# Haar-wavelet attention, layer norm and two-pass top-2 expert routing with gating

A Trainium2 kernel in raw Bass, and a series of changes to it. Each change is traced through the code, then its result is given.

The kernel loads 4096 tokens as 32 tiles of 128 rows into `x`, normalizes them in four groups of eight, and computes gate logits and Haar coefficients on TensorE. Tokens are scattered to per-expert regions in DRAM, and two passes over 39 expert tiles run the two-layer experts through rings of eight row buffers. Wavelet attention runs in eight steps of four tiles, some before, one between and some after the passes, and its result gates the final output. Each engine has its own hand-written instruction stream. Inside the block, only named semaphores order the streams: 16 per DMA, 1 per compute step, awaited by explicit `wait_ge`.

## The inputs

The reference program's inputs, by name, type and shape:

~~~text
L0_attn_query: float32 [16, 256, 128]
L0_attn_W_qkv: float32 [384, 128]
L0_attn_b_qkv: float32 [384]
L0_attn_W_out: float32 [128, 128]
L0_attn_b_out: float32 [128]
L0_attn_weight_q: float32 [16, 3, 8]
L0_attn_weight_v: float32 [16, 3, 8]
L0_ffn_gate_W: float32 [128, 8]
L0_ffn_gate_b: float32 [8]
L0_ffn_W1: float32 [8, 128, 256]
L0_ffn_b1: float32 [8, 256]
L0_ffn_W2: float32 [8, 256, 128]
L0_ffn_b2: float32 [8, 128]
L0_ffn_ln_gamma: float32 [128]
L0_ffn_ln_beta: float32 [128]
~~~

## The kernel

This version passes the check below. Parts that the changes do not touch are left out, as marked.

~~~python
from contextlib import ExitStack
import numpy as np
import concourse.bass as bass
from concourse import mybir
F32 = mybir.dt.float32
BF16 = mybir.dt.bfloat16
I32 = mybir.dt.int32
U32 = mybir.dt.uint32
ALU = mybir.AluOpType
ACT = mybir.ActivationFunctionType
AX_X = mybir.AxisListType.X
P = 128
E = 8
H = 256
TOKENS = 16 * 256
TILES = TOKENS // P
GT = 8
GROUPS = TILES // GT
ST = 4
STEPS = TILES // ST
K = 2
REG = TOKENS + P
ROWS = (E + 1) * REG
EXPERT_TILES = TILES - 1 + E
RING = 8
UNROLL = 8
NORM_V = (5, 2, 2, 2)
BEFORE = 4
BETWEEN = 5
WARM = (14, 4, 0)
POOL_GATES = (0, 2, 4)
GATE_N = 64
GATE_FROM = 6
LN_GROUPS = ((0, 1), (1, 2), (2, GROUPS))
PAIR = 2
TABLE = 48
W1_COLS = H + 2
ROW1 = P + 4
ROW2 = 2 * P + 2
NOWHERE = 1.0e6
EPS = 1e-5
C1 = 0.7071067811865476
def haar_matrix():
    c = np.float32(C1)
    m = np.zeros((P, P), np.float32)
    for k in range(P // 8):
        m[8 * k:8 * k + 8, k] = c * c * c
        m[8 * k:8 * k + 4, 16 + k] = c * c * c
        m[8 * k + 4:8 * k + 8, 16 + k] = -c * c * c
    for k in range(P // 4):
        m[4 * k:4 * k + 2, 32 + k] = c * c
        m[4 * k + 2:4 * k + 4, 32 + k] = -c * c
    for k in range(P // 2):
        m[2 * k, 64 + k] = c
        m[2 * k + 1, 64 + k] = -c
    return m
LEVELS = ((0, 16), (16, 32), (32, 64), (64, 128))
def consts():
    pad1 = np.zeros((P, ROW1), np.float32)
    pad1[:, P] = pad1[:, P + 3] = NOWHERE
    pad2 = np.zeros((P, ROW2), np.float32)
    pad2[:, 2 * P + 1] = NOWHERE
    p, t = np.arange(P), np.arange(TILES)
    line = np.concatenate([np.arange(E), np.tile(np.arange(E) * REG, K),
                           np.tril(np.ones((E, E))).ravel(), np.arange(EXPERT_TILES)]).astype(np.float32)
    square = {"identity": np.eye(P), "haar": haar_matrix(), "before": np.triu(np.ones((P, P)), 1),
              "tok": t[None, :] * P + p[:, None], "lines": np.tile(line, (P, 1))}
    return {"consts": np.concatenate([np.asarray(v, np.float32) for v in square.values()], axis=1),
            "haar_t": np.ascontiguousarray(haar_matrix().T), "pad1": pad1, "pad2": pad2}
def build(nc, io, out):
    ctx = ExitStack()
    with ctx:
        def sb(name, shape, dt=F32):
            return ctx.enter_context(nc.sbuf_tensor(name, shape, dt))
        def sem(name):
            return ctx.enter_context(nc.semaphore(name))
        rows1_dram = nc.dram_tensor("rows1", [ROWS, ROW1], F32).ap()
        rows2_dram = nc.dram_tensor("rows2", [ROWS, ROW2], F32).ap()
        z_dram = nc.dram_tensor("z_by_token", [TOKENS, P], F32).ap()
        b2_dram = nc.dram_tensor("b2_parts", [3, E, P], BF16).ap()
        wq, wv, wo = (sb(n, [P, P]) for n in ("wq", "wv", "wo"))
        vectors_bc = sb("vectors_bc", [P, 3 * P])
        bo_bc, gamma_bc, beta_bc = (vectors_bc[:, n * P:(n + 1) * P] for n in range(3))
        gw = sb("gw", [P, GATE_N])
        gb_bc = sb("gb_bc", [P, E])
        att_cols = sb("att_cols", [P, 8])
        att_scale = sb("att_scale", [P, 6])
        haar_t = sb("haar_t_sb", [P, P])
        before = sb("before_sb", [P, P], BF16)
        ones = sb("ones", [P, P], BF16)
        LINE = E + K * E + E * E + EXPERT_TILES
        consts_sb = sb("consts_sb", [P, 3 * P + TILES + LINE])
        ident, haar, before_f = (consts_sb[:, n * P:(n + 1) * P] for n in range(3))
        tok = consts_sb[:, 3 * P:3 * P + TILES]
        lines = consts_sb[:, 3 * P + TILES:]
        iota_e = lines[:, 0:E]
        region = lines[:, E:E + K * E]
        tril = lines[:, E + K * E:E + K * E + E * E]
        iota_t = lines[:, E + K * E + E * E:]
        pad1, pad2 = sb("pad1_sb", [P, ROW1]), sb("pad2_sb", [P, ROW2])
        eps_col = sb("eps_col", [P, 1])
        warm = sb("warm", [P, 1])
        w2 = sb("w2_sb", [P, E * 2 * P])
        w1_all = sb("w1_all", [P, E * W1_COLS])
        w1 = [sb(f"w1_{j}", [P, W1_COLS]) for j in range(2 * PAIR)]
        b2_row = sb("b2_row", [E, P])
        b2_rest = sb("b2_rest", [E, 2, P])
        b2_part = sb("b2_part", [E, 3, P], BF16)
        b2 = sb("b2_sb", [P, E * P], BF16)
        x = sb("x", [P, TILES * P])
        s = sb("s", [P, TILES * P])
        rows = [sb(f"rows_{b}", [P, GT, ROW1]) for b in range(GROUPS)]
        slot1 = [sb(f"slot1_{b}", [P, GT], I32) for b in range(GROUPS)]
        stats = sb("stats", [P, TILES, 6])
        moments = sb("moments", [P, TILES, 2])
        dev = sb("dev", [P, TILES])
        rstd = sb("rstd", [P, TILES])
        shift = sb("shift", [P, TILES])
        xt = [sb(f"xt_{u}", [P, ST * P]) for u in range(2)]
        hx = [sb(f"hx_{n}", [P, ST * P]) for n in range(STEPS)]
        logits = sb("logits", [P, GT, E])
        top = sb("top", [P, GT, 8])
        top_at = sb("top_at", [P, GT, 8], U32)
        onehot = sb("onehot", [P, GT, K, E], BF16)
        shifted = sb("shifted", [P, GT, E + 1])
        expd = sb("expd", [P, GT, E + 1])
        total = sb("total", [P, GT])
        places = sb("places", [P, GT, K * E])
        chosen = sb("chosen", [P, GT, K, E])
        slots = sb("slots", [P, GT, K])
        carry = sb("carry", [P, K * E])
        qw = [sb(f"qw_{b}", [P, ST * P]) for b in range(2)]
        prod = [sb(f"prod_{b}", [P, ST * P]) for b in range(2)]
        y_sb = [sb(f"y_sb_{b}", [P, ST * P]) for b in range(2)]
        counts = sb("counts", [1, K * E])
        counts_i = sb("counts_i", [1, K * E], I32)
        n_tiles = sb("n_tiles", [1, K * E])
        tri = sb("tri", [1, K, E, E])
        ends = sb("ends", [1, K, E])
        past = sb("past", [1, K, EXPERT_TILES, E])
        past_n = sb("past_n", [1, K, EXPERT_TILES, E])
        t_expert = sb("t_expert", [1, K, EXPERT_TILES])
        t_start = sb("t_start", [1, K, EXPERT_TILES])
        t_row = sb("t_row", [1, K, EXPERT_TILES])
        table_row = sb("table_row", [1, K * TABLE], I32)
        table_expert = sb("table_expert", [1, K * TABLE], I32)
# ... lines 147 to 159 left out
        bank = [ctx.enter_context(nc.psum_tensor(f"bank{i}", [P, 512], F32)) for i in range(8)]
        ps_x, ps_lg, ps_rk, ps_q, ps_v, ps_y, ps_s = bank[0:2], bank[2], bank[3], bank[4], bank[5], bank[6], bank[7]
        ps_t, ps_h, ps_o = bank[0:2], bank[2:4], bank[4:6]
        x_in = [sem(f"x_in_{g}") for g in range(GROUPS + 1)]
        const_in = sem("const_in")
        att_in = sem("att_in")
        late_in = sem("late_in")
        b_in = sem("b_in")
        zeroed = sem("zeroed")
        set_up = sem("set_up")
        b_parts = sem("b_parts")
# ... lines 171 to 235 left out
        def tail_order():
            gated_steps = 0
            for n in range(BETWEEN, STEPS + 1):
                yield "attention", n
                while n >= GATE_FROM and gated_steps < min(2 * (n - GATE_FROM + 1), n):
                    yield "gate", gated_steps
                    gated_steps += 1
            for n in range(gated_steps, STEPS):
                yield "gate", n
        z_in = [sem(f"z_in_{n}") for n in range(STEPS)]
        silu_done = sem("silu_done")
        gated = [sem(f"gated_{n}") for n in range(STEPS)]
        out_stored = sem("out_stored")
        query_v = io["query"].rearrange("b l d -> (b l) d").rearrange("(t p) d -> p t d", p=P)
        out_v = out.rearrange("b l d -> (b l) d").rearrange("(t p) d -> p t d", p=P)
        z_v = z_dram.rearrange("(t p) d -> p t d", p=P)
        def cols(ap, t, n=1):
            return ap[:, t * P:(t + n) * P]
        def by_tile(ap, n):
            return ap.rearrange("p (t c) -> p t c", t=n)
        def entries(eng, table, k, first, n):
            top = (E - 1) if table is table_expert else E * REG
            width = E if table is pad_at else TABLE
            _, values = nc.values_load_multi_w_load_instructions(
                table[0:1, bass.ds(first + k * width, n)], engines=[eng.engine], min_val=0, max_val=top,
                skip_runtime_bounds_check_because="VectorE clamps every entry to this range")
            return values
        def fill(eng, k, dst, pad, done):
            for at in entries(eng, pad_at, k, 0, E):
                eng.dma_start(dst[bass.ds(at, P), :], pad[:, :]).then_inc(done, 16)
        def tiles(eng, first, end, step, table=None, k=0, ahead=0):
            def turn(t0, i, n):
                loaded = []
                def entry(j):
                    if not loaded:
                        loaded.extend(entries(eng, table, k, t0 + ahead, n))
                    return loaded[j]
                for j in range(n):
                    step(t0 + j, i + (first + j) // RING, (first + j) % RING, lambda j=j: entry(j))
            loops = (end - first) // UNROLL
            with eng.Fori(0, loops) as i:
                turn(i * UNROLL + first, i * (UNROLL // RING), UNROLL)
            rest = first + loops * UNROLL
            if rest < end:
                turn(rest, loops * (UNROLL // RING), end - rest)
        def haar_beside(n):
            return {0: (GROUPS, GROUPS + 1), 1: (GROUPS + 2,), 2: (GROUPS + 3,)}.get(n, ())
        def gate_step(eng, n):
            eng.wait_ge(silu_done, n + 1)
            eng.wait_ge(s_sbuf, n + 1)
            eng.tensor_tensor(cols(z, n * ST, ST), cols(z, n * ST, ST), cols(s, n * ST, ST), ALU.mult)\
                .then_inc(gated[n], 1)
            eng.wait_ge(gated[n], 1)
            eng.tensor_tensor(cols(z, n * ST, ST), cols(z, n * ST, ST), cols(x, n * ST, ST), ALU.add)\
                .then_inc(gated[n], 1)
        block = ctx.enter_context(nc.Block())
        @block.sync
        def _(sp):
            for u in range(2):
                sp.dma_start(by_tile(cols(x, u * ST, ST), ST), query_v[:, u * ST:(u + 1) * ST, :]).then_inc(x_in[u], 16)
            for g in range(1, GROUPS):
                sp.dma_start(by_tile(cols(x, g * GT, GT), GT), query_v[:, g * GT:(g + 1) * GT, :])\
                    .then_inc(x_in[g + 1], 16)
            loads = [(wq[:, :], io["wq_t"]), (wv[:, :], io["wv_t"]), (wo[:, :], io["wo_t"]),
                     (haar_t[:, :], io["haar_t"]), (att_cols[:, :], io["att_cols"]),
                     (vectors_bc[:, :], io["vectors"].rearrange("(a n) -> a n", a=1).to_broadcast([P, 3 * P]))]
            for dst, src in loads:
                sp.dma_start(dst, src).then_inc(att_in, 16)
            sp.dma_start(b2_row[:, :], io["b2"]).then_inc(b_in, 16)
            late = [(w2[:, :].rearrange("p (e c d) -> p e c d", e=E, c=2),
                     io["w2"].rearrange("e (c p) d -> p e c d", p=P)),
                    (w1_all[:, :].rearrange("p (e h) -> p e h", e=E)[:, :, 0:H], io["w1"].rearrange("e p h -> p e h")),
                    (w1_all[:, :].rearrange("p (e h) -> p e h", e=E)[:, :, H:W1_COLS], io["b1"]),
                    (pad1[:, :], io["pad1"]), (pad2[:, :], io["pad2"])]
            for dst, src in late:
                sp.dma_start(dst, src).then_inc(late_in, 16)
            sp.wait_ge(late_in, 16 * 5)
            sp.dma_start(rows1_dram[E * REG:E * REG + P, :], pad1[:, :]).then_inc(pads1, 16)
            sp.dma_start(rows2_dram[E * REG:E * REG + P, :], pad2[:, :]).then_inc(pads2, 16)
            sp.wait_ge(b_parts, 5)
            for k in range(3):
                sp.dma_start(b2_dram[k], b2_part[:, k, :]).then_inc(b_stored, 16)
            sp.wait_ge(b_stored, 48)
            sp.wait_ge(zeroed, 1)
            sp.dma_start(b2[0:3, :], b2_dram.rearrange("k e n -> k (e n)")).then_inc(b_loaded, 16)
            sp.wait_ge(pads_known, 1)
            fill(sp, 0, rows1_dram, pad1, pads1)
            fill(sp, 1, rows2_dram, pad2, pads2)
            for ps in passes:
                src, width = (rows1_dram, ROW1) if ps.k == 0 else (rows2_dram, ROW2)
                def load_rows(t, turn, j, row):
                    sp.dma_start(row_in[j][:, 0:width], src[bass.ds(row, P), :]).then_inc(ps.rows_in[j], 16)
                sp.wait_ge(table_done, ps.k + 1)
                first = entries(sp, table_row, ps.k, 0, RING)
                if ps.k == 0:
                    for g in range(GROUPS):
                        sp.wait_ge(sent[g], 16 * GT)
                    sp.wait_ge(pads1, 16 * (E + 1))
                else:
                    for j in range(RING):
                        sp.wait_ge(passes[0].sent[j], 16 * len(range(j, EXPERT_TILES, RING)))
                    sp.wait_ge(pads2, 16 * (E + 1))
                    sp.wait_ge(passes[0].row_read, EXPERT_TILES)
                for t, row in enumerate(first):
                    load_rows(t, 0, t, row)
                def step(t, turn, j, row):
                    row = row()
                    sp.wait_ge(ps.row_read, t - RING + 1)
                    load_rows(t, turn, j, row)
                tiles(sp, RING, EXPERT_TILES, step, table_row, ps.k)
            for j in range(RING):
                sp.wait_ge(passes[1].sent[j], 16 * len(range(j, EXPERT_TILES, RING)))
            for n in range(STEPS):
                sp.dma_start(by_tile(cols(z, n * ST, ST), ST), z_v[:, n * ST:(n + 1) * ST, :]).then_inc(z_in[n], 16)
            for n in range(STEPS):
                sp.wait_ge(gated[n], 2)
                sp.dma_start(out_v[:, n * ST:(n + 1) * ST, :], by_tile(cols(z, n * ST, ST), ST))\
                    .then_inc(out_stored, 16)
            sp.wait_ge(out_stored, 16 * STEPS)
        @block.gpsimd
        def _(pool):
            pool.memset(b2[:, :].bitcast(I32), 0).then_inc(zeroed, 1)
            pool.memset(ones[:, :], 1.0).then_inc(zeroed, 1)
            pool.memset(gw[:, :], 0.0).then_inc(zeroed, 1)
            pool.memset(eps_col[:, :], EPS).then_inc(zeroed, 1)
            for g in range(GROUPS):
                pool.wait_ge(meta_done, g + 1)
                for t in range(GT):
                    pool.indirect_dma_start(
                        out=rows1_dram[:, :], out_offset=bass.IndirectOffsetOnAxis(ap=slot1[g][:, t:t + 1], axis=0),
                        in_=rows[g][:, t, :], in_offset=None,
                        bounds_check=ROWS - 1, oob_is_err=False).then_inc(sent[g], 16)
            for ps in passes:
                dst, width, last = (rows2_dram, ROW2, ROWS - 1) if ps.k == 0 else (z_dram, P, TOKENS - 1)
                def step(t, turn, j, _):
                    pool.wait_ge(ps.row_done, t + 1)
                    pool.sem_inc(ps.scattering, 1)
                    pool.indirect_dma_start(
                        out=dst[:, :], out_offset=bass.IndirectOffsetOnAxis(ap=place[j][:, 0:1], axis=0),
                        in_=row_out[j][:, 0:width], in_offset=None,
                        bounds_check=last, oob_is_err=False).then_inc(ps.sent[j], 16)
                tiles(pool, 0, EXPERT_TILES, step)
            for n in POOL_GATES:
                gate_step(pool, n)
        @block.tensor
        def _(pe):
            def transposes(g):
                for u in range(2):
                    if g > u + 1:
                        pe.wait_ge(hx_sbuf, g - 1 - (g - u) % 2)
                    for t in range(ST):
                        at = ST * u + t
                        if at < NORM_V[g]:
                            pe.wait_ge(xn_done, sum(NORM_V[:g]) + at + 1)
                        else:
                            pe.wait_ge(xn_act, GT * g + at + 1 - sum(NORM_V[:g + 1]))
                        mm = pe.transpose(cols(ps_x[u], t), rows[g][:, ST * u + t, 0:P], ident[:, :])
                    mm.then_inc(xt_psum, 1)
            def gate(g):
                if g:
                    pe.wait_ge(logits_sbuf, g)
                for u in range(2):
                    pe.wait_ge(xt_sbuf, 2 * g + u + 1)
                    for t in range(ST):
                        at = (ST * u + t) * GATE_N
                        mm = pe.matmul(ps_lg[:, at:at + GATE_N], cols(xt[u], t), gw[:, :], start=True, stop=True)
                mm.then_inc(logits_psum, 1)
            def haar_coefs(n):
                if n < GROUPS:
                    pe.wait_ge(xt_sbuf, 2 * min(n + 1, GROUPS - 1) + n % 2 + 1)
                if n >= 2:
                    pe.wait_ge(hx_sbuf, n - 1)
                for t in range(ST):
                    at = ST * n + t
                    mm = pe.matmul(cols(ps_x[n % 2], t), rows[at // GT][:, at % GT, 0:P], haar[:, :],
                                   start=True, stop=True)
                mm.then_inc(hx_psum, 1)
            def ranks(g):
                pe.wait_ge(onehot_done, g + 1)
                if g:
                    pe.wait_ge(carry_done, g)
                    pe.wait_ge(places_done, g)
                oh = onehot[:, :, :, :].rearrange("p t k e -> p t (k e)")
                n = K * E
                for t in range(GT):
                    pe.matmul(ps_rk[:, GT * n:GT * n + n], ones[:, :], oh[:, t, :], start=(t == 0), stop=(t == GT - 1))
                mm = pe.matmul(ps_rk[:, 0:GT * n], before[:, :], oh.rearrange("p t n -> p (t n)"),
                               start=True, stop=False, skip_group_check=True)
                for t in range(GT - 1):
                    later = GT - 1 - t
                    mm = pe.matmul(ps_rk[:, (t + 1) * n:GT * n].rearrange("p (t n) -> p t n", t=later), ones[:, :],
                                   oh[:, t:t + 1, :].to_broadcast([P, later, n]), start=False,
                                   stop=(t == GT - 2), skip_group_check=True)
                mm.then_inc(rank_psum, 1)
            def q_of(n):
                if n:
                    pe.wait_ge(qw_done, n)
                pe.wait_ge(hx_sbuf, n + 1)
                pe.matmul(ps_q[:, :], wq[:, :], hx[n][:, :], start=True, stop=True).then_inc(q_psum, 1)
            def v_of(n):
                if n:
                    pe.wait_ge(prod_done, n)
                pe.matmul(ps_v[:, :], wv[:, :], hx[n][:, :], start=True, stop=True).then_inc(v_psum, 1)
            def y_of(n):
                pe.wait_ge(prod_done, n + 1)
                if n:
                    pe.wait_ge(y_sbuf, n)
                for t in range(ST):
                    mm = pe.matmul(cols(ps_y, t), cols(prod[n % 2], t), wo[:, :], start=True, stop=True)
                mm.then_inc(y_psum, 1)
            def s_of(n):
                pe.wait_ge(y_sbuf, n + 1)
                if n:
                    pe.wait_ge(s_sbuf, n)
                pe.matmul(ps_s[:, :], haar_t[:, :], y_sb[n % 2][:, :], start=True, stop=True).then_inc(s_psum, 1)
            def attention(n):
                if 0 < n < STEPS:
                    q_of(n)
                if n:
                    y_of(n - 1)
                if n < STEPS:
                    v_of(n)
                if n:
                    s_of(n - 1)
                for later in haar_beside(n):
                    haar_coefs(later)
            def keep_warm(n):
                for _ in range(n):
                    pe.matmul(ps_s[:, :], ones[:, :], ones[:, None, :].to_broadcast([P, 4, P]), start=True, stop=True)
            pe.wait_ge(zeroed, 4)
            keep_warm(WARM[0])
            pe.wait_ge(const_in, 16)
            pe.wait_ge(gate_in, 16)
            for g in range(GROUPS):
                transposes(g)
                if g in (1, 2):
                    keep_warm(WARM[g])
                gate(g)
                if g:
                    haar_coefs(g - 1)
                if g == 0:
                    pe.wait_ge(set_up, 1)
                if g == GROUPS - 1:
                    pe.wait_ge(att_in, 16 * 6)
                    q_of(0)
                ranks(g)
            haar_coefs(GROUPS - 1)
            for n in range(BEFORE):
                attention(n)
            pe.wait_ge(b_loaded, 16)
            pe.wait_ge(late_in, 16 * 5)
            pe.wait_ge(hx_sbuf, STEPS)
            for ps in passes:
                def turn_rows(turn, j):
                    pe.wait_ge(ps.rows_in[j], 16 * (turn + 1))
                    pe.transpose(ps_t[j % 2][:, 0:P], row_in[j][:, 0:P], ident[:, :]).then_inc(ps.et_psum, 1)
                def layer1(t, j):
                    pe.wait_ge(ps.et_sbuf, t + 1)
                    for c in range(2):
                        mm = pe.matmul(cols(ps_h[j % 2], c), cols(w1[j % 4], c), et[j % 2][:, :], start=True, stop=True)
                    mm.then_inc(ps.hid_psum, 1)
                def layer2(t, j, expert, fresh=False):
                    pe.wait_ge(ps.hid_sbuf, t + 1)
                    if not fresh:
                        pe.wait_ge(ps.o_read, t - 1)
                    o = ps_o[j % 2][:, 0:P]
                    for c in range(2):
                        pe.matmul(o, cols(hid[j % 2], c), w2[:, bass.ds(expert * 2 * P + c * P, P)],
                                  start=(c == 0), stop=False)
                    pe.matmul(o, ones[:, :], b2[:, bass.ds(expert * P, P)],
                              start=False, stop=True).then_inc(ps.o_psum, 1)
                if ps.k == 1:
                    pe.wait_ge(passes[0].o_read, EXPERT_TILES)
                    for n in range(BEFORE, BETWEEN):
                        attention(n)
                pe.wait_ge(table_done, ps.k + 1)
                first = entries(pe, table_expert, ps.k, 0, 4)
                turn_rows(0, 0)
                turn_rows(0, 1)
                layer1(0, 0)
                turn_rows(0, 2)
                pe.wait_ge(prod_done, BEFORE if ps.k == 0 else BETWEEN)
                for t in range(1, 3):
                    layer1(t, t)
                    turn_rows(0, t + 2)
                    layer2(t - 1, t - 1, first[t - 1], fresh=True)
                def step(t, turn, j, expert, ahead=True):
                    layer1(t, j)
                    if ahead:
                        turn_rows(turn + (j + 2) // RING, (j + 2) % RING)
                    layer2(t - 1, (j - 1) % RING, expert())
                last = EXPERT_TILES - 2 - (EXPERT_TILES - 2 - 3) % UNROLL
                tiles(pe, 3, last, step, table_expert, ps.k, ahead=-1)
                left = entries(pe, table_expert, ps.k, last - 1, EXPERT_TILES - last + 1)
                for n, t in enumerate(range(last, EXPERT_TILES)):
                    step(t, t // RING, t % RING, lambda n=n: left[n], ahead=t + 2 < EXPERT_TILES)
                t = EXPERT_TILES - 1
                layer2(t, t % RING, left[-1])
            pe.wait_ge(passes[1].o_read, EXPERT_TILES)
            for n in range(BETWEEN, STEPS + 1):
                attention(n)
        @block.scalar
        def _(act):
            act.dma_start(consts_sb[:, :], io["consts"]).then_inc(const_in, 16)
            act.wait_ge(zeroed, 4)
            act.dma_start(gw[:, 0:E], io["gate_w"]).then_inc(gate_in, 16)
            act.dma_start(gb_bc[:, :], io["gate_b"].rearrange("(a n) -> a n", a=1).to_broadcast([P, E]))\
                .then_inc(gate_bias_in, 16)
            act.wait_ge(zeroed, 4)
            act.activation(warm[:, :], eps_col[:, 0:1], ACT.Sqrt)
            def deviations(n):
                act.wait_ge(moments_done, LN_GROUPS[n][1])
                t = slice(GT * LN_GROUPS[n][0], GT * LN_GROUPS[n][1])
                act.activation(dev[:, t], moments[:, t, 1], ACT.Sqrt, bias=eps_col[:, 0:1]).then_inc(dev_done, 1)
            def normalize(g):
                act.wait_ge(shift_done, [first < g + 1 for first, _ in LN_GROUPS].count(True))
                for t in range(NORM_V[g], GT):
                    at = GT * g + t
                    act.activation(rows[g][:, t, 0:P], cols(x, at), ACT.Identity,
                                   bias=shift[:, at:at + 1], scale=rstd[:, at:at + 1]).then_inc(xn_act, 1)
            def xt_copy(g):
                for u in range(2):
                    act.wait_ge(xt_psum, 2 * g + u + 1)
                    if g:
                        act.wait_ge(logits_psum, g)
                    act.activation(xt[u][:, :], ps_x[u][:, :], ACT.Copy).then_inc(xt_sbuf, 1)
            def hx_copy(n):
                act.wait_ge(hx_psum, n + 1)
                act.activation(hx[n][:, :], ps_x[n % 2][:, :], ACT.Copy).then_inc(hx_sbuf, 1)
            def exps(g):
                act.wait_ge(shifted_done, g + 1)
                if g:
                    act.wait_ge(weight1_done, 2 * g)
                act.activation(expd[:, :, :], shifted[:, :, :], ACT.Exp).then_inc(exp_done, 1)
            def qw_of(n):
                act.wait_ge(q_psum, n + 1)
                if n >= 2:
                    act.wait_ge(prod_done, n - 1)
                src, dst = by_tile(ps_q[:, :], ST), by_tile(qw[n % 2][:, :], ST)
                for k, (a, b) in enumerate(LEVELS):
                    if k == 0:
# ... lines 577 to 583 left out
            def y_copy(n):
                act.wait_ge(y_psum, n + 1)
                if n >= 2:
                    act.wait_ge(s_psum, n - 1)
                act.activation(y_sb[n % 2][:, :], ps_y[:, :], ACT.Copy).then_inc(y_sbuf, 1)
            def attention(n):
                if n < STEPS:
                    qw_of(n)
                if n:
                    y_copy(n - 1)
                for later in haar_beside(n):
                    hx_copy(later)
# ... lines 596 to 605 left out
            hx_copy(0)
            for g in range(2, GROUPS):
                exps(g - 1)
                normalize(g)
                xt_copy(g)
                hx_copy(g - 1)
            exps(GROUPS - 1)
            hx_copy(GROUPS - 1)
            act.wait_ge(set_up, 4)
            for n in range(BEFORE):
                attention(n)
            act.wait_ge(late_in, 16 * 5)
            act.wait_ge(table_done, 1)
            for ps in passes:
                def turned(t, j, expert):
                    act.activation(w1[j % 4][:, :], w1_all[:, bass.ds(expert * W1_COLS, W1_COLS)], ACT.Copy)
                    act.wait_ge(ps.et_psum, t + 1)
                    act.activation(et[j % 2][:, :], ps_t[j % 2][:, 0:P], ACT.Copy).then_inc(ps.et_sbuf, 1)
                def relu(t, j, fresh=False):
                    act.wait_ge(ps.hid_psum, t + 1)
                    if not fresh:
                        act.wait_ge(ps.o_psum, t - 1)
                    for c in range(2):
                        ins = act.activation(cols(hid[j % 2], c), cols(ps_h[j % 2], c), ACT.Relu,
                                             bias=w1[j % 4][:, H + c:H + c + 1])
                    ins.then_inc(ps.hid_sbuf, 1)
                def deviation(t, j, fresh=False):
                    act.wait_ge(ps.moments, t + 1)
                    if not fresh:
                        act.wait_ge(ps.rstd, t - 1)
                    act.activation(std2[j % 2][:, :], mv2[j % 2][:, 1:2], ACT.Sqrt, bias=eps_col[:, 0:1])\
                        .then_inc(ps.std, 1)
# ... lines 638 to 645 left out
                for t in range(4):
                    relu(t, t, fresh=t < 2)
                    turned(t + 2, t + 2, first[t + 2])
                    if ps.k == 1 and t >= 2:
                        deviation(t - 2, t - 2, fresh=True)
                def step(t, turn, j, expert):
                    relu(t, j)
                    if expert is not None:
                        turned(t + 2, (j + 2) % RING, expert())
                    if ps.k == 1:
                        deviation(t - 2, (j - 2) % RING)
# ... lines 657 to 662 left out
            for what, n in tail_order():
# ... lines 664 to 667 left out
                else:
                    act.wait_ge(z_in[n], 16)
                    act.activation(cols(z, n * ST, ST), cols(z, n * ST, ST), ACT.Silu).then_inc(silu_done, 1)
        @block.vector
        def _(dve):
            def moments_of(g):
                dve.wait_ge(x_in[g + 1 if g else 0], 16)
                for t in range(GT * g, GT * g + GT):
                    if t == ST:
                        dve.wait_ge(x_in[1], 16)
                    ins = dve.bn_stats(stats[:, t, :], cols(x, t))
                ins.then_inc(stats_done, 1)
                dve.wait_ge(stats_done, g + 1)
                for t in range(GT * g, GT * g + GT):
                    ins = dve.bn_aggr(moments[:, t, :], stats[:, t, :])
                ins.then_inc(moments_done, 1)
            def rstd_of(n):
                t = slice(GT * LN_GROUPS[n][0], GT * LN_GROUPS[n][1])
                dve.wait_ge(dev_done, n + 1)
                dve.reciprocal(rstd[:, t], dev[:, t]).then_inc(rstd_done, 1)
                dve.wait_ge(rstd_done, n + 1)
                dve.scalar_tensor_tensor(shift[:, t], moments[:, t, 0], -1.0, rstd[:, t], ALU.mult, ALU.mult)\
                    .then_inc(shift_done, 1)
            def normalize(g):
                for t in range(NORM_V[g]):
                    at = GT * g + t
                    dve.tensor_scalar(rows[g][:, t, 0:P], cols(x, at), moments[:, at, 0:1],
                                      rstd[:, at:at + 1], ALU.subtract, ALU.mult).then_inc(xn_done, 1)
# ... lines 696 to 718 left out
            def weights(g):
                dve.wait_ge(exp_done, g + 1)
                dve.tensor_reduce(total[:, :], expd[:, :, 0:E], AX_X, ALU.add).then_inc(total_done, 1)
                dve.wait_ge(total_done, g + 1)
                dve.reciprocal(rows[g][:, :, P + 1], total[:, :]).then_inc(weight1_done, 1)
                dve.wait_ge(weight1_done, 2 * g + 1)
                dve.tensor_tensor(rows[g][:, :, P + 2], expd[:, :, E], rows[g][:, :, P + 1], ALU.mult)\
                    .then_inc(weight1_done, 1)
# ... lines 727 to 742 left out
            def attention(n):
                if n < STEPS:
                    dve.wait_ge(v_psum, n + 1)
                    dve.wait_ge(qw_done, n + 1)
                    if n >= 2:
                        dve.wait_ge(y_psum, n - 1)
                    v, q, o = (by_tile(a[:, :], ST) for a in (ps_v, qw[n % 2], prod[n % 2]))
                    b = LEVELS[0][1]
                    dve.scalar_tensor_tensor(o[:, :, 0:b], v[:, :, 0:b], att_scale[:, 1:2], q[:, :, 0:b],
                                             ALU.add, ALU.mult)
                    dve.tensor_tensor(o[:, :, b:P], v[:, :, b:P], q[:, :, b:P], ALU.mult).then_inc(prod_done, 1)
                if n:
                    dve.wait_ge(s_psum, n)
                    dve.tensor_tensor(by_tile(cols(s, (n - 1) * ST, ST), ST), by_tile(ps_s[:, :], ST),
                                      bo_bc[:, None, :].to_broadcast([P, ST, P]), ALU.add).then_inc(s_sbuf, 1)
            table_steps = [0]
            def table_next(ins):
                table_steps[0] += 1
                ins.then_inc(table_step, 1)
                dve.wait_ge(table_step, table_steps[0])
            def pad_places():
                dve.wait_ge(carry_done, GROUPS)
                dve.tensor_copy(pad_at[0:1, :], carry[0:1, :]).then_inc(pads_known, 1)
            def tile_counts():
                table_next(dve.tensor_tensor(counts[:, :], carry[0:1, :], region[0:1, :], ALU.subtract))
                table_next(dve.tensor_scalar(counts_i[:, :], counts[:, :], float(P - 1), None, ALU.add))
                table_next(dve.tensor_scalar(counts_i[:, :], counts_i[:, :], 7, None, ALU.logical_shift_right))
                table_next(dve.tensor_copy(n_tiles[:, :], counts_i[:, :]))
                for k in range(K):
                    nt = n_tiles[:, k * E:(k + 1) * E]
                    table_next(dve.tensor_tensor(tri[:, k, :, :], tril[0:1, :].rearrange("a (i j) -> a i j", i=E),
                                                 nt[:, None, :].to_broadcast([1, E, E]), ALU.mult))
                    table_next(dve.tensor_reduce(ends[:, k, :], tri[:, k, :, :], AX_X, ALU.add))
# ... lines 776 to 791 left out
            def set_up_attention():
                dve.wait_ge(att_in, 16 * 6)
                dve.tensor_tensor(att_scale[:, 2:5], att_cols[:, 2:5], att_cols[:, 5:8], ALU.mult).then_inc(set_up, 1)
                dve.tensor_scalar(att_scale[:, 1:2], att_cols[:, 1:2], 8 * C1 ** 3, None, ALU.mult)\
                    .then_inc(set_up, 1)
                dve.wait_ge(set_up, 3)
                dve.scalar_tensor_tensor(att_scale[:, 0:1], att_cols[:, 0:1], 8 * C1 ** 3, att_scale[:, 2:3],
                                         ALU.mult, ALU.mult).then_inc(set_up, 1)
# ... lines 800 to 843 left out
            ps = passes[0]
            def step1(t, turn, j, _=None, fresh=False):
                a, b = row_in[j], row_out[j]
                if not fresh:
                    dve.wait_ge(ps.sent[j], 16 * turn)
                dve.wait_ge(ps.o_psum, t + 1)
                dve.tensor_copy(place[j][:, :], a[:, P:P + 1])
                eo = ps_o[j % 2][:, 0:P]
                dve.scalar_tensor_tensor(b[:, 0:P], eo, 0.5, a[:, 0:P], ALU.mult, ALU.add)
                dve.scalar_tensor_tensor(b[:, P:2 * P], eo, a[:, P + 1:P + 2], a[:, 0:P], ALU.mult, ALU.add)\
                    .then_inc(ps.o_read, 1)
                dve.tensor_copy(b[:, 2 * P:2 * P + 2], a[:, P + 2:P + 4]).then_inc(ps.row_read, 1)
# ... lines 856 to 861 left out
            def mix(t, j):
                c = j % 2
                dve.wait_ge(ps2.o_psum, t + 1)
                dve.scalar_tensor_tensor(res[c][:, :], ps_o[c][:, 0:P], row_in[j][:, 2 * P:2 * P + 1],
                                         row_in[j][:, P:2 * P], ALU.mult, ALU.add).then_inc(ps2.o_read, 1)
            def statistics(t, j):
                dve.wait_ge(ps2.o_read, t + 1)
                dve.bn_stats(st2[j % 2][:, :], res[j % 2][:, :]).then_inc(ps2.stats, 1)
            def spread(t, j):
                dve.bn_aggr(mv2[j % 2][:, :], st2[j % 2][:, :]).then_inc(ps2.moments, 1)
            def centre(t, j):
                dve.wait_ge(ps2.moments, t + 1)
                dve.scalar_tensor_tensor(cent[j % 4][:, :], res[j % 2][:, :], mv2[j % 2][:, 0:1], gamma_bc[:, :],
                                         ALU.subtract, ALU.mult).then_inc(ps2.cent, 1)
            def invert(t, j):
                dve.wait_ge(ps2.std, t + 1)
                dve.reciprocal(rstd2[j % 2][:, :], std2[j % 2][:, :]).then_inc(ps2.rstd, 1)
            def finish(t, j):
                dve.wait_ge(ps2.cent, t + 1)
                dve.wait_ge(ps2.rstd, t + 1)
                dve.scalar_tensor_tensor(row_out[j][:, 0:P], cent[j % 4][:, :], rstd2[j % 2][:, 0:1],
                                         beta_bc[:, :], ALU.mult, ALU.add).then_inc(ps2.row_done, 1)
            def token(t, turn, j, fresh):
                if fresh:
                    dve.wait_ge(passes[0].sent[j], 16 * len(range(j, EXPERT_TILES, RING)))
                else:
                    dve.wait_ge(ps2.sent[j], 16 * turn)
                dve.tensor_copy(place[j][:, :], row_in[j][:, 2 * P + 1:2 * P + 2]).then_inc(ps2.row_read, 1)
            def step2(t, turn, j, _=None, fresh=False, behind=2):
                j1, j2 = (j - 1) % RING, (j - 2) % RING
                mix(t, j)
# ... lines 893 to 915 left out
def kernel(L0_attn_query, L0_attn_W_qkv, L0_attn_b_qkv, L0_attn_W_out, L0_attn_b_out, L0_attn_weight_q,
# ... lines 917 to 936 left out
    io = {n: nc.dram_tensor(f"in_{n}", v.shape, mybir.dt.from_np(v.dtype), kind="ExternalInput").ap()
          for n, v in arrays.items()}
    out = nc.dram_tensor("out", (16, 256, P), F32, kind="ExternalOutput").ap()
# ... lines 940 to 943 left out
~~~

## The check

Each version is built for the chip and then run in the instruction-level simulator with its race detector on. The run must end, and the outputs must be finite and agree with the reference within bounds. A version can fail by a data race (a PSUM bank conflict among them), a semaphore race, a deadlock, NaN or inf, wrong values, a read of memory that it has not written, or a refusal by the build. The simulator fills memory that was never written with NaN and refuses most reads of bytes that still belong to an earlier tile.

## Change 1, to the kernel above

~~~diff
--- before.py
+++ after.py
@@ -23,16 +23,15 @@
 ROWS = (E + 1) * REG
 EXPERT_TILES = TILES - 1 + E
 RING = 8
-UNROLL = 8
 NORM_V = (5, 2, 2, 2)
 BEFORE = 4
 BETWEEN = 5
-WARM = (14, 4, 0)
+WARM_START = 10
+WARM_GATE = 4
 POOL_GATES = (0, 2, 4)
 GATE_N = 64
 GATE_FROM = 6
 LN_GROUPS = ((0, 1), (1, 2), (2, GROUPS))
-PAIR = 2
 TABLE = 48
 W1_COLS = H + 2
 ROW1 = P + 4
@@ -102,7 +101,7 @@
         warm = sb("warm", [P, 1])
         w2 = sb("w2_sb", [P, E * 2 * P])
         w1_all = sb("w1_all", [P, E * W1_COLS])
-        w1 = [sb(f"w1_{j}", [P, W1_COLS]) for j in range(2 * PAIR)]
+        w1 = [sb(f"w1_{j}", [P, W1_COLS]) for j in range(4)]
         b2_row = sb("b2_row", [E, P])
         b2_rest = sb("b2_rest", [E, 2, P])
         b2_part = sb("b2_part", [E, 3, P], BF16)
@@ -272,12 +271,12 @@
                     return loaded[j]
                 for j in range(n):
                     step(t0 + j, i + (first + j) // RING, (first + j) % RING, lambda j=j: entry(j))
-            loops = (end - first) // UNROLL
+            loops = (end - first) // RING
             with eng.Fori(0, loops) as i:
-                turn(i * UNROLL + first, i * (UNROLL // RING), UNROLL)
-            rest = first + loops * UNROLL
+                turn(i * RING + first, i, RING)
+            rest = first + loops * RING
             if rest < end:
-                turn(rest, loops * (UNROLL // RING), end - rest)
+                turn(rest, loops, end - rest)
         def haar_beside(n):
             return {0: (GROUPS, GROUPS + 1), 1: (GROUPS + 2,), 2: (GROUPS + 3,)}.get(n, ())
         def gate_step(eng, n):
@@ -291,8 +290,7 @@
         block = ctx.enter_context(nc.Block())
         @block.sync
         def _(sp):
-            for u in range(2):
-                sp.dma_start(by_tile(cols(x, u * ST, ST), ST), query_v[:, u * ST:(u + 1) * ST, :]).then_inc(x_in[u], 16)
+            sp.dma_start(by_tile(cols(x, 0, ST), ST), query_v[:, 0:ST, :]).then_inc(x_in[0], 16)
             for g in range(1, GROUPS):
                 sp.dma_start(by_tile(cols(x, g * GT, GT), GT), query_v[:, g * GT:(g + 1) * GT, :])\
                     .then_inc(x_in[g + 1], 16)
@@ -463,13 +461,13 @@
                 for _ in range(n):
                     pe.matmul(ps_s[:, :], ones[:, :], ones[:, None, :].to_broadcast([P, 4, P]), start=True, stop=True)
             pe.wait_ge(zeroed, 4)
-            keep_warm(WARM[0])
+            keep_warm(WARM_START)
             pe.wait_ge(const_in, 16)
             pe.wait_ge(gate_in, 16)
             for g in range(GROUPS):
                 transposes(g)
-                if g in (1, 2):
-                    keep_warm(WARM[g])
+                if g == 1:
+                    keep_warm(WARM_GATE)
                 gate(g)
                 if g:
                     haar_coefs(g - 1)
@@ -524,7 +522,7 @@
                     if ahead:
                         turn_rows(turn + (j + 2) // RING, (j + 2) % RING)
                     layer2(t - 1, (j - 1) % RING, expert())
-                last = EXPERT_TILES - 2 - (EXPERT_TILES - 2 - 3) % UNROLL
+                last = EXPERT_TILES - 2 - (EXPERT_TILES - 2 - 3) % RING
                 tiles(pe, 3, last, step, table_expert, ps.k, ahead=-1)
                 left = entries(pe, table_expert, ps.k, last - 1, EXPERT_TILES - last + 1)
                 for n, t in enumerate(range(last, EXPERT_TILES)):
@@ -536,19 +534,19 @@
                 attention(n)
         @block.scalar
         def _(act):
+            act.dma_start(by_tile(cols(x, ST, ST), ST), query_v[:, ST:2 * ST, :]).then_inc(x_in[1], 16)
             act.dma_start(consts_sb[:, :], io["consts"]).then_inc(const_in, 16)
             act.wait_ge(zeroed, 4)
             act.dma_start(gw[:, 0:E], io["gate_w"]).then_inc(gate_in, 16)
             act.dma_start(gb_bc[:, :], io["gate_b"].rearrange("(a n) -> a n", a=1).to_broadcast([P, E]))\
                 .then_inc(gate_bias_in, 16)
-            act.wait_ge(zeroed, 4)
             act.activation(warm[:, :], eps_col[:, 0:1], ACT.Sqrt)
             def deviations(n):
                 act.wait_ge(moments_done, LN_GROUPS[n][1])
                 t = slice(GT * LN_GROUPS[n][0], GT * LN_GROUPS[n][1])
                 act.activation(dev[:, t], moments[:, t, 1], ACT.Sqrt, bias=eps_col[:, 0:1]).then_inc(dev_done, 1)
             def normalize(g):
-                act.wait_ge(shift_done, [first < g + 1 for first, _ in LN_GROUPS].count(True))
+                act.wait_ge(shift_done, sum(first <= g for first, _ in LN_GROUPS))
                 for t in range(NORM_V[g], GT):
                     at = GT * g + t
                     act.activation(rows[g][:, t, 0:P], cols(x, at), ACT.Identity,
~~~

The load of `x` tiles 4 to 7 moves from the sync queue to the scalar queue, the warm-up and unroll constants are renamed, folded or reduced, and a repeated `zeroed` wait goes. Two things are to be checked: whether `x_in[1]` and `cols(x, ST, ST)` are each served by exactly one load, and whether the remaining `zeroed` wait orders the `eps_col` memset before the `warm` activation.

The sync queue loads tiles 0–3 on `x_in[0]`, and its group loop loads tiles 8–31 on `x_in[2]` to `x_in[4]`. The scalar queue's first instruction loads `cols(x, ST, ST)`, tiles 4–7, on `x_in[1]`. So each tile has one writer, and each semaphore has one DMA worth 16, whose full count means all data landed. `moments_of(0)` waits for `x_in[1]` before `bn_stats` of tile 4. ScalarE's `normalize(0)` follows through `moments_done`, `dev_done` and `shift_done`.

GpSimd raises `zeroed` exactly four times, once per memset, `eps_col` included, so a count of 4 needs all four. The kept `act.wait_ge(zeroed, 4)` precedes the `warm` activation in ScalarE's stream, and nothing lowers the count. The second wait added no order.

The rest keeps its values, but for the opening warm-up count. `UNROLL` equalled `RING`, `2 * PAIR` is 4, `WARM[2]` was 0, and `first <= g` equals `first < g + 1` for integers. The four dropped opening `keep_warm` matmuls wrote only `ps_s`, which `s_of` overwrites in full with `start=True`.

Verdict: it passes the check.

Result: the version passed the check.

## Change 2, to the kernel above

~~~diff
--- before.py
+++ after.py
@@ -471,20 +471,17 @@
                 if g in (1, 2):
                     keep_warm(WARM[g])
                 gate(g)
-                if g:
-                    haar_coefs(g - 1)
+                haar_coefs(g)
                 if g == 0:
                     pe.wait_ge(set_up, 1)
-                if g == GROUPS - 1:
-                    pe.wait_ge(att_in, 16 * 6)
-                    q_of(0)
                 ranks(g)
-            haar_coefs(GROUPS - 1)
+            pe.wait_ge(att_in, 16 * 6)
             for n in range(BEFORE):
                 attention(n)
             pe.wait_ge(b_loaded, 16)
             pe.wait_ge(late_in, 16 * 5)
-            pe.wait_ge(hx_sbuf, STEPS)
+            pe.wait_ge(prod_done, BEFORE)
+            pe.wait_ge(hx_sbuf, min(BEFORE + GROUPS, STEPS))
             for ps in passes:
                 def turn_rows(turn, j):
                     pe.wait_ge(ps.rows_in[j], 16 * (turn + 1))
@@ -508,6 +505,8 @@
                     pe.wait_ge(passes[0].o_read, EXPERT_TILES)
                     for n in range(BEFORE, BETWEEN):
                         attention(n)
+                    pe.wait_ge(prod_done, BETWEEN)
+                    pe.wait_ge(hx_sbuf, min(BETWEEN + GROUPS, STEPS))
                 pe.wait_ge(table_done, ps.k + 1)
                 first = entries(pe, table_expert, ps.k, 0, 4)
                 turn_rows(0, 0)
~~~

On TensorE, `haar_coefs(g)` now follows `gate(g)` in the same iteration, the explicit `q_of(0)` goes, and the waits on `att_in`, `prod_done` and `hx_sbuf` are rearranged. Two things are to be checked: whether each `xt_sbuf` count that `haar_coefs(g)` awaits follows from transposes already issued, and whether `q_psum` is raised once for every `qw_of(n)`, step 0 included.

`haar_coefs(n)` for n below 4 waits for `xt_sbuf` at `2 * min(n + 1, GROUPS - 1) + n % 2 + 1`: 3, 6, 7 and 8 for n = 0 to 3. Each `transposes(g)` raises `xt_psum` twice, and `xt_copy(g)` turns each into one `xt_sbuf`. When TensorE reaches `haar_coefs(g)` in iteration g, only 2(g + 1) can exist: 2, 4, 6, 8. The first three needs exceed them.

The circle closes at g = 0. TensorE holds on `xt_sbuf` at 3. The third count comes from `xt_copy(1)`, where ScalarE waits for `xt_psum` at 3. That comes from `transposes(1)`, which stands behind the held wait on TensorE. `ranks(0)` stands there too, so `rank_psum` stays 0 and VectorE gets no ranks.

`q_psum` is a second fault. `attention(n)` calls `q_of(n)` only for `0 < n < STEPS`, so seven increments remain, while `qw_of(7)` waits for 8 and step 0's product is never computed. TensorE never gets as far as `attention`, so the `xt_sbuf` deadlock is met first.

Verdict: it deadlocks.

Result: the version deadlocked.

~~~text
DeadlockException: Deadlock detected!
simulate(): machine quiescent with 33 timeline(s) still parked — deadlock:
  core 0 I-1029: parked on DeviceAcquire { device: Engine { engine: PE, component: WAIT_STAGE }, role: OTHER, parts: DeviceParts { mask: 65535, mode: 0 } }
  core 0 I-1029: parked on SemWait { wait: SyncWait { sync_type: semaphore, id: 124, ant_name: Some("xt_sbuf"), wait_mode: sem_ge_imm, wait_value: Some(3), wait_reg: None }, receive_overhead_ns: 29 }
  core 0 I-1030: parked on DeviceAcquire { device: Engine { engine: PE, component: WAIT_STAGE }, role: OTHER, parts: DeviceParts { mask: 65535, mode: 0 } }
  core 0 I-1031: parked on DeviceAcquire { device: Engine { engine: PE, component: WAIT_STAGE }, role: OTHER, parts: DeviceParts { mask: 65535, mode: 0 } }
[cut]
~~~

## Change 3, to the kernel above

~~~diff
--- before.py
+++ after.py
@@ -536,6 +536,7 @@
                 attention(n)
         @block.scalar
         def _(act):
+            act.dma_start(by_tile(cols(x, ST, ST), ST), query_v[:, ST:2 * ST, :]).then_inc(x_in[1], 16)
             act.dma_start(consts_sb[:, :], io["consts"]).then_inc(const_in, 16)
             act.wait_ge(zeroed, 4)
             act.dma_start(gw[:, 0:E], io["gate_w"]).then_inc(gate_in, 16)
~~~

The scalar queue gains an opening `dma_start` that loads `x` tiles 4 to 7 and increments `x_in[1]`, while the sync queue's loads stay as they are. Two things are to be checked: whether all DMA writes to `cols(x, ST, ST)` are ordered against each other, and whether `x_in[1]` at 16 means that no write to those tiles is outstanding when `bn_stats` reads them.

The sync loop's u = 1 iteration writes `cols(x, ST, ST)`, columns 512 to 1023, from `query_v[:, ST:2 * ST, :]`. The scalar queue's new first instruction writes the same columns from the same source. Neither is preceded by any wait. The DMA page of the Trainium skill says that SP and ACT feed separate rings on the same 16 engines, and that only a waited completion semaphore orders one DMA after another. The two writes of tiles 4–7 are therefore unordered, and the race detector rejects the pair. Their bytes are equal, so this overlap alone would not change values on a chip.

`x_in[1]` now receives 16 + 16 = 32, while `moments_of(0)` waits for 16. Each load has 128 partitions and adds 1 per engine, so 8 counts from each already make 16. The same page warns that a wait on a semaphore shared by two DMAs in flight can pass before one of them has fully landed, because the other's early completions fill the count. So `bn_stats` may read partitions not yet written, a second fault that does reach a chip. The two writes are issued before that read, so their data race is met first.

Verdict: it fails with a data race.

Result: the version failed with a data race.

~~~text
RaceCondition: Single-core race (core 0)
WRITE(x) without proper synchronization with prior op WRITE(x) that updates x_in_1 to 16, but this WRITE only waited on x_in_1 >= 0. Both are SDMA packets (numbered per (queue, engine) ring, over the whole run, in the order their producers registered them): prior is packets on HWDGE queue of Activation (qActDynamicHW) engines 0,1,2,3,4,5,6,7,8,9,10,11,12,13,14,15 (#0 on engine 0); current is packets on HWDGE queue of SP (qSPDynamicHW) engines 0,1,2,3,4,5,6,7,8,9,10,11,12,13,14,15 (#1 on engine 0): different DMA queues, and nothing but a waited semaphore orders packets across queues. Remedy: wa [cut]
[cut]
~~~
